# A change to a kernel

A Trainium2 kernel in Tile for eight cores. Each change is traced through the code before it is run; then its result is given, and at the end why.

## The inputs

From the reference program:

~~~python
kernel_name = 'mk_adj_ffn_d1_adj_r2_a5049e'
~~~

The reference program's inputs, by name, type and shape, before any split over the cores:

~~~text
x: bfloat16 [10000, 128]
adj: bfloat16 [10000, 10000]
L0_gnn_item_feat: bfloat16 [10000, 128]
L0_gnn_W_item: bfloat16 [128, 128]
L0_gnn_b_item: bfloat16 [128]
L0_gnn_W_user: bfloat16 [128, 128]
L0_gnn_b_user: bfloat16 [128]
L0_ffn_gate_w: bfloat16 [128, 8]
L0_ffn_gate_b: bfloat16 [8]
L0_ffn_W1: bfloat16 [8, 128, 256]
L0_ffn_b1: bfloat16 [8, 256]
L0_ffn_W2: bfloat16 [8, 256, 128]
L0_ffn_b2: bfloat16 [8, 128]
~~~

## The kernel

This version passes the check below.

~~~python
from concourse import bass, mybir
from concourse.kernels.custom_comms.operand import get_peer_info
from concourse.libnrt import ArmIdentity, PhysicalAddress
BF = mybir.dt.bfloat16
F32 = mybir.dt.float32
U32 = mybir.dt.uint32
ALU = mybir.AluOpType
ACT = mybir.ActivationFunctionType
ET = mybir.EngineType
NBLK = 10
ROWS = 1250
QC = 2500
NB = 40
FS = 320
FO = 32
NCH = 4
CB = NB // NCH
RANKS = list(range(8))
GROUPS = [(0, 4), (4, 7), (7, 9), (9, 10)]
PHYS = {ArmIdentity(k, n=128).logical: k for k in range(128)}
def route(logical):
    return get_peer_info(PhysicalAddress.from_phys(PHYS[logical]), PhysicalAddress.from_phys(PHYS[logical - logical % 8]))
def input_shard_spec():
    ax = ("core_a", "core_b", "hbm")
    return {"x": (ax, None), "adj": (ax, None)}
def kernel(tc, ins, outs):
    nc = tc.nc
    adj, x, feat = ins["adj"], ins["x"], ins["L0_gnn_item_feat"]
    out = outs[0]
    with (
        tc.sbuf_pool(name="const", bufs=1) as cp,
        tc.sbuf_pool(name="tr", bufs=2) as tp,
        tc.sbuf_pool(name="work", bufs=3) as wp,
        tc.sbuf_pool(name="work2", bufs=2) as wp2,
        tc.psum_pool(name="pagg", bufs=2) as pagg,
        tc.psum_pool(name="pmisc", bufs=1) as pm,
        tc.psum_pool(name="ph", bufs=2) as ph,
    ):
        nat = [cp.tile([128, 4, 4, 640], BF, name=f"nat{i}") for i in range(3)]
        F = cp.tile([128, NB, FS], BF, name="F")
        xs = cp.tile([128, NBLK, 128], BF, name="xs")
        w1 = cp.tile([128, 8, 256], BF, name="w1")
        w2 = cp.tile([128, 8, 2, 128], BF, name="w2")
        outb = cp.tile([128, NBLK, 128], BF, name="outb")
        every = cp.tile([128, 8, NBLK, 128], BF, name="every")
        xnT = cp.tile([128, NBLK, 128], BF, name="xnT")
        mv1 = cp.tile([128, NBLK, 2], F32, name="mv1")
        rs1 = cp.tile([128, NBLK], F32, name="rs1")
        b1 = cp.tile([128, 2, 8], F32, name="b1")
        sa = [cp.tile([128, 131], BF, name=f"sa{i}") for i in range(2)]
        cwp = [cp.tile([128, 128], BF, name=f"cwp{i}") for i in range(2)]
        y = pm.tile([128, 4, 128], F32, name="y")
        bank = lambda name: pm.tile([128, 512], F32, name=name)
        W = lambda name, shape, dt=F32: wp.tile(shape, dt, name=name)
        def load_adj(blk, ch):
            n = nat[blk % 3]
            c0 = ch * CB * 64
            w = min(CB * 64, QC - c0)
            for g in range(4):
                col = g * QC + c0
                if blk < 9:
                    nc.sync.dma_start(
                        out=n[g * 32:g * 32 + 32, ch, :, :w],
                        in_=adj[:1152, col:col + w].rearrange("(r j b) c -> b j r c", j=32, b=9)[blk])
                else:
                    base = adj[1152:, col:col + w]
                    nc.sync.dma_start(
                        out=n[g * 32:g * 32 + 26, ch, :, :w],
                        in_=bass.AP(base.tensor, base.offset, [[10000, 26], [24 * 10000, 4], [1, w]]))
        def load_feat(ch):
            b0 = ch * CB
            b1_ = min(b0 + CB, NB - 1)
            for g in range(4):
                src = feat[g * QC:(g + 1) * QC, :]
                nc.sync.dma_start(
                    out=F[g * 32:g * 32 + 32, b0:b1_, FO:FO + 256],
                    in_=src[b0 * 64:b1_ * 64, :].rearrange("(b i q) c -> i b (q c)", i=32, q=2))
                if ch == NCH - 1:
                    nc.sync.dma_start(
                        out=F[g * 32:g * 32 + 2, NB - 1, FO:FO + 256],
                        in_=src[39 * 64:, :].rearrange("(i q) c -> i (q c)", q=2))
        def small(name, shape, src):
            t = cp.tile(shape, BF, name=name)
            nc.gpsimd.dma_start(out=t[:], in_=src)
            return t
        Ts, Ps = {}, {}
        def transpose_unit(blk, ch):
            if ch == 0:
                Ts[blk] = tp.tile([128, NB, 4, 32], U32, name="T")
            n = nat[blk % 3][:].bitcast(U32)
            nc.vector.transpose(
                out=Ts[blk][:, ch * CB:(ch + 1) * CB].rearrange("p b r j -> p r b j"),
                in_=n[:, ch, :, :].rearrange("p r (b i) -> p r b i", i=32))
        def stream_unit(blk, b0, n_):
            if b0 == 0:
                Ps[blk] = pagg.tile([128, 512], F32, name="P")
            Tb = Ts[blk][:].rearrange("p b r j -> p b (r j)").bitcast(BF).rearrange("p b (u q) -> p b u q", q=2)
            for b in range(b0, b0 + n_):
                for q in range(2):
                    nc.tensor.matmul(
                        Ps[blk][:, q:q + 129], lhsT=Tb[:, b, :, q], rhs=F[:, b, FO - 1 + q * 129:FO - 1 + q * 129 + 129],
                        start=(b == 0 and q == 0), stop=(b == NB - 1 and q == 1), skip_group_check=True)
        prologue = tc.manual_schedule(engines={ET.PE, ET.DVE, ET.Activation, ET.Pool, ET.SP})
        prologue.__enter__()
        nc.vector.memset(F[:, NB - 1, :], 0.0)
        nc.vector.memset(F[:, :, FO - 1:FO], 1.0)
        nc.vector.memset(F[:, :, FO + 256:FO + 257], 1.0)
        warm = cp.tile([1, 8], F32, name="warm")
        nc.vector.memset(warm[:], 0.0)
        nc.scalar.activation(out=warm[:], in_=warm[:], func=ACT.Gelu)
        wi_n = cp.tile([128, 128], BF, name="wi_n")
        wu_n = cp.tile([128, 128], BF, name="wu_n")
        for ch in range(NCH):
            load_adj(0, ch)
            load_feat(ch)
            if ch == 0:
                nc.sync.dma_start(out=xs[:, :9, :], in_=x[:1152, :].rearrange("(p b) c -> p b c", b=9))
            if ch == 1:
                nc.sync.dma_start(out=wi_n[:], in_=ins["L0_gnn_W_item"][:, :])
                nc.sync.dma_start(out=wu_n[:], in_=ins["L0_gnn_W_user"][:, :])
        ones = cp.tile([128, 128], F32, name="ones")
        nc.vector.memset(ones[:], 1.0)
        nc.vector.memset(xs[:, 9, :], 0.0)
        wi_p = cp.tile([128, 2, 128], BF, name="wi_p")
        nc.vector.memset(wi_p[:], 0.0)
        gb8 = cp.tile([128, 8], BF, name="gb8")
        nc.vector.memset(gb8[:], 0.0)
        b2 = cp.tile([128, 128], BF, name="b2")
        nc.vector.memset(b2[:], 0.0)
        b1n = cp.tile([128, 256], BF, name="b1n")
        nc.vector.memset(b1n[:], 0.0)
        mhalf = cp.tile([128, NBLK], F32, name="mhalf")
        nc.vector.memset(mhalf[:], -0.5)
        nc.gpsimd.memset(nat[0][:, 3, :, QC - 1920:], 0.0)
        ident = cp.tile([128, 128], F32, name="ident")
        nc.gpsimd.affine_select(out=ident[:], in_=ones[:], pattern=[[-1, 128]], base=0,
                                channel_multiplier=1, compare_op=ALU.is_equal, fill=0.0)
        identb = cp.tile([128, 128], BF, name="identb")
        nc.scalar.copy(out=identb[:], in_=ident[:])
        row = lambda e: identb[:, e:e + 1].broadcast_to([128, 128])
        for r in range(4):
            nc.gpsimd.dma_start(out=xs[r * 32:r * 32 + 26, 9, :], in_=x[1152 + r * 24:1152 + r * 24 + 26, :])
        nc.gpsimd.dma_start(out=b1n[0:8, :], in_=ins["L0_ffn_b1"][:, :])
        nc.gpsimd.dma_start(out=wi_p[:, 0, 0:1], in_=ins["L0_gnn_b_item"][:, None])
        nc.gpsimd.dma_start(out=wi_p[:, 1, 126:127], in_=ins["L0_gnn_b_item"][:, None])
        nc.gpsimd.dma_start(out=wi_p[:, 1, 127:128], in_=ins["L0_gnn_b_user"][:, None])
        nc.gpsimd.dma_start(out=gb8[0:1, :], in_=ins["L0_ffn_gate_b"][None, :])
        gw_b = small("gw_b", [128, 8], ins["L0_ffn_gate_w"][:, :])
        nc.gpsimd.dma_start(out=b2[0:8, :], in_=ins["L0_ffn_b2"][:, :])
        for t in sa:
            nc.gpsimd.memset(t[:, 130:131], 1.0)
        for t in cwp:
            nc.gpsimd.memset(t[:], 0.0)
        for i in (1, 2):
            nc.gpsimd.memset(nat[i][:, 3, :, QC - 1920:], 0.0)
        wiT = cp.tile([128, 2, 128], BF, name="wiT")
        wuT = cp.tile([128, 128], BF, name="wuT")
        gw = cp.tile([128, 8], F32, name="gw")
        iota = cp.tile([128, 8], F32, name="iota")
        for ch in range(NCH):
            load_adj(1, ch)
        nc.sync.dma_start(out=w1[:], in_=ins["L0_ffn_W1"][:, :, :].rearrange("e d h -> d e h"))
        for ch in range(NCH):
            load_adj(2, ch)
        nc.sync.dma_start(out=w2[:], in_=ins["L0_ffn_W2"][:, :, :].rearrange("e (p k) d -> p e k d", k=2))
        def ln_stats(b0, b1_):
            for blk in range(b0, b1_):
                st = wp.tile([128, 6], F32, name="st1")
                nc.vector.bn_stats(out=st[:], in_=xs[:, blk, :])
                nc.vector.bn_aggr(out=mv1[:, blk, :], in_=st[:])
        def ln_x():
            for blk in range(NBLK):
                nc.vector.tensor_scalar(out=outb[:, blk, :], in0=xs[:, blk, :], scalar1=mv1[:, blk, 0:1],
                                        scalar2=rs1[:, blk:blk + 1], op0=ALU.subtract, op1=ALU.mult)
        def ln_xT(b0, b1_):
            ptb = bank("C")[:].bitcast(BF)
            for blk in range(b0, b1_):
                nc.tensor.transpose(ptb[:, (blk - b0) * 128:(blk - b0 + 1) * 128], outb[:, blk, :], identb[:])
            nc.scalar.copy(out=xnT[:, b0:b1_, :], in_=ptb[:, :(b1_ - b0) * 128])
        def setup_weights():
            ptb = bank("A")[:].bitcast(BF)
            nc.scalar.copy(out=wi_p[:, 0, 1:128], in_=wi_n[:, 0:127])
            nc.scalar.copy(out=wi_p[:, 1, 125:126], in_=wi_n[:, 127:128])
            for k in range(2):
                nc.tensor.transpose(ptb[:, k * 128:k * 128 + 128], wi_p[:, k, :], identb[:])
            nc.tensor.transpose(ptb[:, 256:384], wu_n[:], identb[:])
            for k in range(2):
                nc.tensor.transpose(ptb[:, 384 + 128 * k:512 + 128 * k], b1nv[:, k, :], identb[:])
            nc.scalar.copy(out=wiT[:].rearrange("p k c -> p (k c)"), in_=ptb[:, 0:256])
            nc.scalar.copy(out=wuT[:], in_=ptb[:, 256:384])
            nc.scalar.copy(out=b1[:], in_=ptb[:, 384:640].rearrange("p (k e) -> p k e", k=2)[:, :, 0:8])
            nc.scalar.mul(out=gb8[:], in_=gb8[:], mul=0.5)
            nc.scalar.mul(out=gw[:], in_=gw_b[:], mul=0.5)
        def rstd_x():
            nc.gpsimd.tensor_scalar(out=rs1[:], in0=mv1[:, :, 1], scalar1=1e-5, scalar2=None, op0=ALU.add)
            nc.gpsimd.tensor_tensor(out=rs1[:], in0=rs1[:], in1=mhalf[:], op=ALU.pow)
            for e in range(8):
                nc.gpsimd.memset(iota[:, e:e + 1], float(e))
        def prologue_step(g):
            if g == 0:
                ln_x()
            if g == 2:
                setup_weights()
            if g in (5, 6, 7):
                ln_xT((g - 5) * 4, min((g - 4) * 4, NBLK))
        b1nv = b1n[:].rearrange("e (p k) -> e k p", k=2)
        transpose_unit(0, 0)
        ln_stats(0, 8)
        transpose_unit(0, 1)
        ln_stats(8, 10)
        rstd_x()
        load_adj(3, 0)
        load_adj(3, 1)
        prologue.__exit__(None, None, None)
        w1v = w1[:].rearrange("d e (p k) -> d e k p", k=2)
        class Post:
            def __init__(self, blk):
                self.blk = blk
            def sums_out(self):
                nc.scalar.copy(out=sa[self.blk % 2][:, 0:130], in_=Ps[self.blk][:, 0:130])
            def sums_T(self):
                ptb = bank("A")[:].bitcast(BF)
                nc.tensor.transpose(ptb[:, 0:128], sa[self.blk % 2][:, 0:128], identb[:])
                nc.tensor.transpose(ptb[:, 128:256], sa[self.blk % 2][:, 3:131], identb[:])
                self.aT = W("aT", [128, 2, 128], BF)
                nc.scalar.copy(out=self.aT[:].rearrange("p k c -> p (k c)"), in_=ptb[:, 0:256])
            def gnn(self):
                self.p2 = bank("A")
                p2 = self.p2[:, 0:128]
                nc.tensor.matmul(p2, lhsT=xnT[:, self.blk, :], rhs=wuT[:], start=True, stop=False)
                for k in range(2):
                    nc.tensor.matmul(p2, lhsT=self.aT[:, k, :], rhs=wiT[:, k, :], start=False, stop=(k == 1))
            def resid(self):
                self.x1 = W("x1", [128, 128])
                nc.vector.scalar_tensor_tensor(out=self.x1[:], in0=self.p2[:, 0:128], scalar=0.0, in1=xs[:, self.blk, :],
                                               op0=ALU.max, op1=ALU.add)
            def stats(self):
                self.st = W("st", [128, 6])
                nc.vector.bn_stats(out=self.st[:], in_=self.x1[:])
            def aggr(self):
                self.mv = W("mv", [128, 2])
                nc.vector.bn_aggr(out=self.mv[:], in_=self.st[:])
            def rstd(self):
                self.rs = W("rs", [128, 1])
                nc.gpsimd.tensor_scalar(out=self.rs[:], in0=self.mv[:, 1:2], scalar1=1e-5, scalar2=None, op0=ALU.add)
                nc.gpsimd.tensor_tensor(out=self.rs[:], in0=self.rs[:], in1=mhalf[:, 0:1], op=ALU.pow)
            def norm(self):
                nm = W("nm", [128, 1])
                nc.gpsimd.tensor_scalar(out=nm[:], in0=self.mv[:, 0:1], scalar1=self.rs[:], scalar2=-1.0, op0=ALU.mult, op1=ALU.mult)
                self.xn = W("xn", [128, 128])
                nc.scalar.activation(out=self.xn[:], in_=self.x1[:], func=ACT.Identity, bias=nm[:], scale=self.rs[:])
            def norm_dve(self):
                self.xn = W("xn", [128, 128])
                nc.vector.tensor_scalar(out=self.xn[:], in0=self.x1[:], scalar1=self.mv[:, 0:1], scalar2=self.rs[:],
                                        op0=ALU.subtract, op1=ALU.mult)
            def norm_T(self, fast=False):
                p3 = bank("A")
                nc.tensor.transpose(p3[:, 0:128], self.xn[:], ident[:])
                self.nT = W("nT", [128, 128])
                self.nTb = W("nTb", [128, 128], BF)
                if fast:
                    nc.vector.tensor_copy(out=self.nTb[:], in_=p3[:, 0:128])
                    nc.scalar.copy(out=self.nT[:], in_=p3[:, 0:128])
                else:
                    nc.scalar.copy(out=self.nT[:], in_=p3[:, 0:128])
                    nc.gpsimd.tensor_copy(out=self.nTb[:], in_=self.nT[:])
            def gate(self):
                self.p4 = bank("B")
                nc.tensor.matmul(self.p4[:, 0:8], lhsT=row(0), rhs=gb8[:], start=True, stop=False)
                nc.tensor.matmul(self.p4[:, 0:8], lhsT=self.nT[:], rhs=gw[:], start=False, stop=True)
            def top(self):
                self.mx = W("mx", [128, 8])
                nc.vector.max(out=self.mx[:], in_=self.p4[:, 0:8])
            def top_i(self):
                self.ix = W("ix", [128, 8], U32)
                nc.vector.max_index(out=self.ix[:], in_max=self.mx[:], in_values=self.p4[:, 0:8])
            def tanh(self):
                self.th = W("th", [128, 8])
                nc.scalar.activation(out=self.th[:], in_=self.p4[:, 0:8], func=ACT.Tanh, scale=-1.0, bias=self.mx[:, 0:1])
            def mask(self, eng=None):
                eng = eng or nc.gpsimd
                ixf = W("ixf", [128, 2])
                eng.tensor_copy(out=ixf[:], in_=self.ix[:, 0:2])
                m0 = W("m0", [128, 8])
                eng.tensor_scalar(out=m0[:], in0=iota[:], scalar1=ixf[:, 0:1], scalar2=None, op0=ALU.is_equal)
                self.m = W("m1", [128, 8])
                eng.tensor_scalar(out=self.m[:], in0=iota[:], scalar1=ixf[:, 1:2], scalar2=None, op0=ALU.is_equal)
                eng.tensor_add(out=self.m[:], in0=self.m[:], in1=m0[:])
            def den(self):
                self.de = W("de", [128, 8])
                nc.vector.tensor_scalar(out=self.de[:], in0=self.th[:], scalar1=1.0, scalar2=None, op0=ALU.add)
            def den_r(self):
                nc.vector.reciprocal(out=self.de[:], in_=self.de[:])
            def exps(self):
                self.sm = W("sm", [128, 1])
                self.ex = W("ex", [128, 8])
                nc.vector.scalar_tensor_tensor(out=self.ex[:], in0=self.th[:], scalar=1.0, in1=self.de[:],
                                               op0=ALU.subtract, op1=ALU.mult, accum_out=self.sm[:])
            def sum_r(self):
                nc.vector.reciprocal(out=self.sm[:], in_=self.sm[:])
            def weights(self):
                self.cw = W("cw", [128, 8])
                nc.vector.scalar_tensor_tensor(out=self.cw[:], in0=self.ex[:], scalar=self.sm[:], in1=self.m[:],
                                               op0=ALU.mult, op1=ALU.mult)
            def weights_b(self, eng=None):
                (eng or nc.gpsimd).tensor_copy(out=cwp[self.blk % 2][:, 0:8], in_=self.cw[:])
            def weights_T(self, fast=False):
                ptb = bank("C")[:].bitcast(BF)
                nc.tensor.transpose(ptb[:, 0:128], cwp[self.blk % 2][:], identb[:])
                self.cT = W("cT", [128, 128], BF)
                if fast:
                    nc.vector.tensor_copy(out=self.cT[:], in_=ptb[:, 0:128])
                else:
                    nc.scalar.copy(out=self.cT[:], in_=ptb[:, 0:128])
            def bias2(self):
                self.p6 = bank("C")
                nc.tensor.matmul(self.p6[:, 0:128], lhsT=self.cT[:], rhs=b2[:], start=True, stop=True)
            def resid2(self):
                self.w = W("w", [128, 128])
                nc.vector.tensor_add(out=self.w[:], in0=self.p6[:, 0:128], in1=self.x1[:])
            def ffn1(self, e):
                if e == 0:
                    self.h1 = wp2.tile([128, 16, 128], BF, name="h1")
                hp = ph.tile([128, 4, 128], F32, name="hp")
                for k in range(2):
                    nc.tensor.matmul(hp[:, k, :], lhsT=w1v[:, e, k, :], rhs=self.nTb[:], start=True, stop=True)
                for k in range(2):
                    nc.scalar.activation(out=self.h1[:, 2 * e + k, :], in_=hp[:, k, :], func=ACT.Gelu, bias=b1[:, k, e:e + 1])
            def ffn1_bias(self, c4):
                hp = ph.tile([128, 4, 128], F32, name="hp")
                for k in range(4):
                    nc.tensor.matmul(hp[:, k, :], lhsT=b1nv[:, k % 2, :], rhs=row(c4 * 2 + k // 2),
                                     start=(k == 0), stop=False, skip_group_check=True)
                return hp
            def ffn1_pair(self, c4, hp):
                if c4 == 0:
                    self.h1 = wp2.tile([128, 16, 128], BF, name="h1")
                for k in range(4):
                    nc.tensor.matmul(hp[:, k, :], lhsT=w1v[:, c4 * 2 + k // 2, k % 2, :], rhs=self.nTb[:],
                                     start=False, stop=True, skip_group_check=True)
                nc.scalar.activation(out=self.h1[:, c4 * 4:c4 * 4 + 4, :], in_=hp[:], func=ACT.Gelu)
            def ffn2(self, e, yt=None):
                yt = yt or y
                for k in range(2):
                    nc.tensor.matmul(yt[:, e % 4, :], lhsT=self.h1[:, 2 * e + k, :], rhs=w2[:, e, k, :], start=(k == 0), stop=(k == 1))
            def scale(self, e):
                self.z = wp2.tile([128, 128], F32, name=f"z{e % 4}")
                nc.scalar.activation(out=self.z[:], in_=y[:, e % 4, :], func=ACT.Identity, scale=self.cw[:, e:e + 1])
                self.zs = getattr(self, "zs", []) + [self.z]
            def add(self, e):
                nc.gpsimd.tensor_add(out=self.zs[e][:], in0=self.zs[e][:], in1=self.zs[e - 1][:])
            def finish(self):
                nc.gpsimd.tensor_add(out=outb[:, self.blk, :], in0=self.zs[7][:], in1=self.w[:])
            def acc(self, e, yt=None):
                o = outb[:, self.blk, :] if e == 7 else self.w[:]
                nc.vector.scalar_tensor_tensor(out=o, in0=(yt or y)[:, e % 4, :], scalar=self.cw[:, e:e + 1], in1=self.w[:],
                                               op0=ALU.mult, op1=ALU.add)
            def op(self, o, part):
                if part == 0:
                    if 17 <= o < 25: self.scale(o - 17)
                    if 19 <= o < 26: self.add(o - 18)
                    if o == 26: self.finish()
                if part == 1:
                    if o == 0: self.sums_out()
                    if o == 1: self.sums_T()
                    if o == 2: self.gnn()
                    if o == 3: self.resid()
                    if o == 4: self.stats()
                    if o == 5:
                        self.aggr()
                        self.rstd()
                    if o == 7: self.norm()
                    if o == 8: self.norm_T()
                    if o == 9: self.gate()
                    if o == 10: self.top()
                    if o == 11:
                        self.top_i()
                        self.tanh()
                    if o == 12:
                        self.mask()
                        self.den()
                    if o == 13: self.den_r()
                    if o == 14: self.exps()
                    if o == 15: self.sum_r()
                    if o == 16:
                        self.weights()
                        self.weights_b()
                    if o == 17: self.weights_T()
                    if o == 18: self.bias2()
                    if o == 19: self.resid2()
                if part == 2:
                    if 9 <= o < 17: self.ffn1(o - 9)
                    if 16 <= o < 24: self.ffn2(o - 16)
        def send(i):
            b0, b1_ = GROUPS[i]
            for arm in tc.SwitchCoreId([ET.Pool], n=128):
                r = arm.logical % 8
                if r:
                    to = route(arm.logical)
                    cc.remote_dma(every[:, r, b0:b1_, :], outb[:, b0:b1_, :], remote_sem=cc.sems[i], pid=to.peer_pid,
                                  routing_id=to.peer_routing_id, dma_engine_mask=to.peer_dma_mask)
                else:
                    cc.wait_entry_barrier(synchronizes=[every[:, 0, b0:b1_, :]])
        def store(i):
            b0, b1_ = GROUPS[i]
            ranks = out[:, :].rearrange("(r i) c -> r i c", r=8)
            for arm in tc.SwitchCoreId([ET.Pool, ET.SP], n=128):
                if arm.logical % 8 == 0:
                    n = sum(route(arm.logical + q).peer_dma_mask.bit_count() for q in RANKS[1:])
                    cc.wait_inc(cc.sems[i], n, acquire=[every[:, 1:, b0:b1_, :]])
                    for r, src in ((slice(0, 1), outb[:].rearrange("p (o b) c -> p o b c", o=1)), (slice(1, 8), every[:, 1:])):
                        if b1_ <= 9:
                            nc.sync.dma_start(
                                out=ranks[r, :1152].rearrange("r (p b) c -> p r b c", b=9)[:, :, b0:b1_],
                                in_=src[:, :, b0:b1_, :])
                        else:
                            for g in range(4):
                                n_ = 24 if g < 3 else 26
                                nc.sync.dma_start(
                                    out=ranks[r, 1152 + 24 * g:1152 + 24 * g + n_].rearrange("r j c -> j r c"),
                                    in_=src[g * 32:g * 32 + n_, :, 9, :])
        posts = [Post(b) for b in range(NBLK)]
        with (
            tc.collective(replica_groups=[RANKS], shared_outs=[every[:]], sems=len(GROUPS)) as cc,
            tc.manual_schedule(engines={ET.PE, ET.DVE, ET.Activation, ET.Pool, ET.SP}),
        ):
            for g in range(8 * NBLK):
                k, sl = divmod(g, 8)
                stream_unit(k, sl * 5, 5)
                if g % 2 == 1 and g // 2 + 2 < NCH * NBLK:
                    n, ch = divmod(g // 2 + 2, NCH)
                    transpose_unit(n, ch)
                    if n + 3 < NBLK:
                        load_adj(n + 3, ch)
                if g < 8:
                    prologue_step(g)
                for part in range(3):
                    for b in range(max(k - 4, 0), k):
                        posts[b].op(g - 8 * (b + 1), part)
                if g == 59:
                    send(0)
                if g == 72:
                    store(0)
            p6, p7, p8, p9 = posts[6:]
            p9.sums_out()
            p8.norm_T(fast=True)
            p7.weights()
            p7.weights_b(nc.vector)
            for o in (24, 25, 26):
                p6.op(o, 0)
            p9.sums_T()
            p8.gate()
            p7.ffn1(7)
            hp = p8.ffn1_bias(0)
            p7.weights_T(fast=True)
            p8.ffn1_pair(0, hp)
            p9.gnn()
            p9.resid()
            send(1)
            for e in range(4):
                p7.ffn2(e)
            p8.top()
            p9.stats()
            p9.aggr()
            p9.rstd()
            p8.top_i()
            p8.tanh()
            p7.bias2()
            p7.resid2()
            hp = p8.ffn1_bias(1)
            p8.ffn1_pair(1, hp)
            p9.norm_dve()
            p8.mask()
            for e in range(4):
                p7.scale(e)
                if e:
                    p7.add(e)
            p8.den()
            p9.norm_T(fast=True)
            p8.den_r()
            p9.gate()
            p8.exps()
            hp = p8.ffn1_bias(2)
            p8.ffn1_pair(2, hp)
            p8.sum_r()
            hp = p8.ffn1_bias(3)
            p8.ffn1_pair(3, hp)
            p9.top()
            p8.weights()
            p9.top_i()
            p8.weights_b(nc.vector)
            p9.tanh()
            p9.mask()
            p8.weights_T(fast=True)
            hp = p9.ffn1_bias(0)
            p9.ffn1_pair(0, hp)
            p8.bias2()
            p9.den()
            for e in range(4, 8):
                p7.ffn2(e)
            for e in range(4, 8):
                p7.scale(e)
                p7.add(e)
            p7.finish()
            hp = p9.ffn1_bias(1)
            p9.ffn1_pair(1, hp)
            p8.resid2()
            p9.den_r()
            ya = pagg.tile([128, 4, 128], F32, name="P")
            for e in range(4):
                p8.ffn2(e, ya)
            for e in range(4):
                p8.acc(e, ya)
                if e == 1:
                    p9.exps()
                if e == 3:
                    p9.sum_r()
            hp = p9.ffn1_bias(2)
            p9.ffn1_pair(2, hp)
            for e in range(4, 8):
                p8.ffn2(e)
            p9.weights()
            p9.weights_b(nc.vector)
            hp = p9.ffn1_bias(3)
            p9.ffn1_pair(3, hp)
            p9.weights_T(fast=True)
            for e in range(4, 8):
                p8.acc(e)
            send(2)
            p9.bias2()
            p9.resid2()
            yb = pagg.tile([128, 4, 128], F32, name="P")
            for e in range(4):
                p9.ffn2(e, yb)
                p9.acc(e, yb)
            for e in range(4, 8):
                p9.ffn2(e)
                p9.acc(e)
            send(3)
            for i in (1, 2, 3):
                store(i)
~~~

## The check

Each version is built for the chip and then run in the instruction-level simulator with its race detector on. The run must end, and the outputs must be finite and agree with the reference within bounds. A version can fail by a data race, a semaphore race, a deadlock, NaN or inf, wrong values, a read of memory that it has not written, or a refusal by the build. The simulator fills memory that was never written with NaN and refuses most reads of bytes that still belong to an earlier tile. Tile gives a tile its slot at its first write; tiles of one tag take their slots in the order in which the code first writes them, while other ready work may be reordered; a deadlock over slots is found when the kernel is built. The race detector takes semaphore waits and drains, with what follows from them, as order. Queue order serves between TensorE's matmuls and transposes, except in the row-tile case below; on another engine it does not order a compute instruction's write after an earlier compute instruction's read, whatever the distance. It also counts as data races, when nothing orders them, two engines on one PSUM bank and 32-partition quadrant, reads included; two matmuls from different row tiles of one tiling mode into one bank and quadrant; and two Pool instructions in which different Q7 cores both read or both write the same 16 partitions, the cores being counted from each operand's start partition. A wait on an engine's compute instruction covers its earlier compute instructions. Most reads of SBUF or PSUM bytes last written under another tensor's name are refused, padding included.

## Change 1, to the kernel above

~~~diff
--- before.py
+++ after.py
@@ -49,7 +49,8 @@
         b1 = cp.tile([128, 2, 8], F32, name="b1")
         sa = [cp.tile([128, 131], BF, name=f"sa{i}") for i in range(2)]
         cwp = [cp.tile([128, 128], BF, name=f"cwp{i}") for i in range(2)]
-        y = pm.tile([128, 4, 128], F32, name="y")
+        ys = [pm.tile([128, 4, 128], F32, name=f"y{i}") for i in range(2)]
+        y = lambda e: ys[e % 2][:, e // 2 % 4, :]
         bank = lambda name: pm.tile([128, 512], F32, name=name)
         W = lambda name, shape, dt=F32: wp.tile(shape, dt, name=name)
         def load_adj(blk, ch):
@@ -265,7 +266,7 @@
                     nc.scalar.copy(out=self.nT[:], in_=p3[:, 0:128])
                     nc.gpsimd.tensor_copy(out=self.nTb[:], in_=self.nT[:])
             def gate(self):
-                self.p4 = bank("B")
+                self.p4 = bank("C")
                 nc.tensor.matmul(self.p4[:, 0:8], lhsT=row(0), rhs=gb8[:], start=True, stop=False)
                 nc.tensor.matmul(self.p4[:, 0:8], lhsT=self.nT[:], rhs=gw[:], start=False, stop=True)
             def top(self):
@@ -339,21 +340,20 @@
                     nc.tensor.matmul(hp[:, k, :], lhsT=w1v[:, c4 * 2 + k // 2, k % 2, :], rhs=self.nTb[:],
                                      start=False, stop=True, skip_group_check=True)
                 nc.scalar.activation(out=self.h1[:, c4 * 4:c4 * 4 + 4, :], in_=hp[:], func=ACT.Gelu)
-            def ffn2(self, e, yt=None):
-                yt = yt or y
+            def ffn2(self, e, y=y):
                 for k in range(2):
-                    nc.tensor.matmul(yt[:, e % 4, :], lhsT=self.h1[:, 2 * e + k, :], rhs=w2[:, e, k, :], start=(k == 0), stop=(k == 1))
+                    nc.tensor.matmul(y(e), lhsT=self.h1[:, 2 * e + k, :], rhs=w2[:, e, k, :], start=(k == 0), stop=(k == 1))
             def scale(self, e):
                 self.z = wp2.tile([128, 128], F32, name=f"z{e % 4}")
-                nc.scalar.activation(out=self.z[:], in_=y[:, e % 4, :], func=ACT.Identity, scale=self.cw[:, e:e + 1])
+                nc.scalar.activation(out=self.z[:], in_=y(e), func=ACT.Identity, scale=self.cw[:, e:e + 1])
                 self.zs = getattr(self, "zs", []) + [self.z]
             def add(self, e):
                 nc.gpsimd.tensor_add(out=self.zs[e][:], in0=self.zs[e][:], in1=self.zs[e - 1][:])
             def finish(self):
                 nc.gpsimd.tensor_add(out=outb[:, self.blk, :], in0=self.zs[7][:], in1=self.w[:])
-            def acc(self, e, yt=None):
+            def acc(self, e, y=y):
                 o = outb[:, self.blk, :] if e == 7 else self.w[:]
-                nc.vector.scalar_tensor_tensor(out=o, in0=(yt or y)[:, e % 4, :], scalar=self.cw[:, e:e + 1], in1=self.w[:],
+                nc.vector.scalar_tensor_tensor(out=o, in0=y(e), scalar=self.cw[:, e:e + 1], in1=self.w[:],
                                                op0=ALU.mult, op1=ALU.add)
             def op(self, o, part):
                 if part == 0:
@@ -385,9 +385,9 @@
                     if o == 16:
                         self.weights()
                         self.weights_b()
-                    if o == 17: self.weights_T()
-                    if o == 18: self.bias2()
-                    if o == 19: self.resid2()
+                    if o == 20: self.weights_T()
+                    if o == 21: self.bias2()
+                    if o == 22: self.resid2()
                 if part == 2:
                     if 9 <= o < 17: self.ffn1(o - 9)
                     if 16 <= o < 24: self.ffn2(o - 16)
@@ -426,6 +426,11 @@
         ):
             for g in range(8 * NBLK):
                 k, sl = divmod(g, 8)
+                def post(part):
+                    for b in range(max(k - 4, 0), k):
+                        posts[b].op(g - 8 * (b + 1), part)
+                post(0)
+                post(2)
                 stream_unit(k, sl * 5, 5)
                 if g % 2 == 1 and g // 2 + 2 < NCH * NBLK:
                     n, ch = divmod(g // 2 + 2, NCH)
@@ -434,9 +439,7 @@
                         load_adj(n + 3, ch)
                 if g < 8:
                     prologue_step(g)
-                for part in range(3):
-                    for b in range(max(k - 4, 0), k):
-                        posts[b].op(g - 8 * (b + 1), part)
+                post(1)
                 if g == 59:
                     send(0)
                 if g == 72:
@@ -507,6 +510,7 @@
             p8.resid2()
             p9.den_r()
             ya = pagg.tile([128, 4, 128], F32, name="P")
+            ya = (lambda t: lambda e: t[:, e % 4, :])(ya)
             for e in range(4):
                 p8.ffn2(e, ya)
             for e in range(4):
@@ -530,6 +534,7 @@
             p9.bias2()
             p9.resid2()
             yb = pagg.tile([128, 4, 128], F32, name="P")
+            yb = (lambda t: lambda e: t[:, e % 4, :])(yb)
             for e in range(4):
                 p9.ffn2(e, yb)
                 p9.acc(e, yb)
~~~

### Trace

1. The hunks in order.
 - `y` becomes two PSUM tiles, `y0` and `y1`, with `y(e)` = `ys[e % 2][:, e // 2 % 4, :]`.
 - `gate` takes tag "C" of `pm` in place of "B".
 - `ffn2`, `scale` and `acc` address their output as `y(e)`.
 - `weights_T`, `bias2`, `resid2` move from o = 17, 18, 19 to 20, 21, 22.
 - In the main loop parts 0 and 2 go before `stream_unit`, part 1 after it.
 - `ya` and `yb` become functions over their `pagg` tiles, twice the same wrapping.
 - The tail between `posts[6:]` and `p8.resid2()` has no hunk: old line 507 maps to new 510, just the +3 accumulated by then, so it is unchanged.

2. PSUM space. `pagg` takes 2 banks and `ph` 2. `pm` had y, A, B, C, and now has y0, y1, A, C, with no caller left for "B". The total is 8 banks of 2 KiB, exactly what there is.

3. Indexing of `y(e)`. e = 0 gives y0 column block 0, e = 1 gives y1 block 0, e = 2 gives y0 block 1, e = 7 gives y1 block 3. Eight experts have eight places. Each `ffn2` group is two matmuls issued back to back with `start=(k == 0)`; the clear touches only bits, by the Trainium skill's page on PSUM, so finished blocks in the same bank keep their data. The names resolve: `y=y` in the class body takes the kernel's lambda, and `scale` closes over it.

4. Does the new part order let a read precede its write? For one block, `ffn2(e)` is at o = 16 + e in part 2, `scale(e)` at o = 17 + e in part 0, so one trip later. `weights` at o = 16 in part 1 writes `cw` before `scale(0)` at o = 17. `norm_T` at o = 8 in part 1 writes `nTb` before `ffn1(0)` at o = 9. `scale(7)` of block b at o = 24 is in part 0, ahead of block b + 1's `ffn2(0)` in part 2 of the same trip, and that writes y(0), last read at o = 17. The order holds.

5. The later `resid2`. It reads `x1` at o = 22; the third next block asks for an `x1` slot at this block's o = 27, with 3 slots. `finish` reads `w` at o = 26. `cwp[b % 2]`, written at o = 16, is read at o = 20 and rewritten at o = 32. All three are in sequence.

6. Tag "C" in the steady loop, one slot. Block b + 1's `gate` at its o = 9 is block b's o = 17; its `top_i` and `tanh` at o = 11 are block b's o = 19. Block b's `weights_T` at 20 is therefore after the last read of that `p4`, and block b's `resid2` at 22 precedes the next gate at 25. In numbers for b = 3: block 4's gate at g = 49, tanh at 51, block 3's `weights_T` at 52, `bias2` at 53, `resid2` at 54, block 5's gate at 57. `ln_xT` uses C at g = 5 to 7, and the first gate is at g = 17. The shift by 3 is exactly what this loop needs.

7. State on leaving the loop at g = 79. Block 6 has o = 23, so its `resid2` (g = 78) is done; block 7 has o = 15, block 8 has o = 7. The last C tile is block 6's `p6`, written at g = 77 and read at g = 78. Block 7's gate was at g = 73 and its tanh at g = 75.

8. Tag "C" in the tail, which kept its order. The calls run:
 - `p8.gate()`: takes C, PE writes `p4` of block 8.
 - `p7.ffn1(7)`, `p8.ffn1_bias(0)`: use `ph` only.
 - `p7.weights_T(fast=True)`: `bank("C")` again, PE transposes into it, then `nc.vector.tensor_copy(out=self.cT[:], in_=ptb[:, 0:128])`.
 - later `p8.top()`, `p8.top_i()`, `p8.tanh()`: read block 8's `p4`.
 With "B" for the gate these were two banks. Now both are one tag with one slot. Can the second tile get the slot before `p8.top`, `p8.top_i` and `p8.tanh` have read the first? A tile's release depends on all its accessors, so it cannot.

9. Is there a schedule that lets the reads go first? The section stands under `tc.manual_schedule(engines={ET.PE, ET.DVE, ET.Activation, ET.Pool, ET.SP})`, taken here as keeping each engine's written order; the tail's hand interleaving rests on that. On VectorE the written order is: `cT` copy of `p7.weights_T`, then `p9.resid`, then `p8.top`, `p8.top_i`. The `cT` copy waits for the PE transpose; the transpose waits for the release of block 8's `p4`; that release waits for `p8.top`, which sits behind the `cT` copy on VectorE. The Trainium skill's page on PSUM states that the VectorE queue is strict FIFO, so `p8.top` cannot overtake. The cycle is closed.

10. Does TensorE offer an escape? Its transposes and matmuls start in program order, by that page, and anyway the blocked transpose is itself in the cycle. Nothing later on PE helps: `p8.ffn1_pair(0, hp)` and `p9.gnn` stand behind it.

11. Further C uses of the tail. `p7.bias2` follows `p8.tanh`, `p9.gate` follows `p7.resid2`, and `p9.top`, `p9.top_i`, `p9.tanh` all precede `p8.weights_T`. `p8.bias2` follows, with `p8.resid2` before `p9.weights_T`. Only the pair in step 8 crosses.

12. `ya` and `yb`: `t[:, e % 4, :]` over a `pagg` tile gives the same blocks as before, for e = 0 to 3. The default `y` serves e = 4 to 7 in y0 and y1 blocks 2 and 3, whose earlier readers, block 7's `scale(4..7)`, are written ahead of `p8.ffn2(4)`.

13. Weighing. The loop was retimed for the shared bank, but the tail still opens block 8's gate tile and then asks for the same slot before that tile's reads. With the written order kept, the wait cycle of step 9 occurs on every run and would be met at build, before any value is computed. If the build were free to move `p8.top`, `p8.top_i` and `p8.tanh` ahead of what waits for that transpose the kernel would get through, which the manual section speaks against. The forecast is a deadlock over the slot of tag "C".

Verdict before the run: it deadlocks (chance of passing: 4 in 100).

### Result

The version deadlocked.

~~~text
concourse.bass_interp.DeadlockException: Deadlock detected!
Tile C_2639 (needed by I-2640, InstMatmult from kernel.py::310) is waiting for a slot of tag 'C' (without tag= or offset=, a tile's tag is its name) of pool 'pmisc' (bufs=1); all of that tag's slots are held by C_2626.
If the tiles on a line above must be live at the same time, raise bufs= for their tag or give some of them another tag.
Core 0, ins I-2642, InstTensorCopy from kernel.py::313 deadlocked waiting for instruction I-2640, InstMatmult from kernel.py::310 to complete in instruction I-2642
Core 0, ins I-2644, InstMatmult from kernel.py::340 deadlocked waiting for instruction I-2640, InstMatmult from kernel.py::310 to start in instruction I-2644
Core 0, ins I-2645, InstMatmult from kernel.py::340 deadlocked waiting for instruction I-2644, InstMatmult from kernel.py::340 to start in instruction I-2645
Core 0, ins I-2646, InstMatmult from kernel.py::340 deadlocked waiting for instruction I-2644, InstMatmult from kernel.py::340 to start in instruction I-2646
Core 0, ins I-2648, InstActivation from kernel.py::342 deadlocked waiting for instruction I-2644, InstMatmult from kernel.py::340 to complete in instruction I-2648
Core 0, ins I-2648, InstActivation from kernel.py::342 deadlocked waiting for instruction I-2646, InstMatmult from /
~~~

## Trying a fix

Steps 8 and 9 found this fault. C_2639 is the tile of p7.weights_T, needed by the transpose I-2640 (line 310); C_2626 is block 8's gate tile. The copy I-2642 (line 313) waits for I-2640 ahead of p8.top. A repair can put p8's reads before that transpose, as the loop does.

~~~diff
--- before.py
+++ after.py
@@ -456,5 +456,4 @@
             p7.ffn1(7)
             hp = p8.ffn1_bias(0)
-            p7.weights_T(fast=True)
             p8.ffn1_pair(0, hp)
             p9.gnn()
@@ -469,4 +468,5 @@
             p8.top_i()
             p8.tanh()
+            p7.weights_T(fast=True)
             p7.bias2()
             p7.resid2()
~~~

The tail's C tiles now come as p8.gate, its three reads, p7.weights_T, p7.bias2, p7.resid2, p9.gate, so each slot request follows the previous tile's last read on every engine. Nothing between the old and new place reads p7.cT, and p7.scale needs only cw. PSUM stays at 8 banks. The remaining risk is a race or second wait hidden behind the deadlock, in the two y banks or the h1 slots; the written order shows none, so a pass is expected. Chance of passing: 90 in 100.

The patched version passed the check.

The pass confirms that, with block 8's gate opened first, putting its reads before `p7.weights_T` cures the deadlock, and it shows no fault hidden behind the deadlock. Of the reasons given before the run, "p7.scale needs only cw" is too short: `scale` also reads `y(e)`, but nothing that comes from `weights_T`. The patch cures the fault by reordering one call and undoes no line of the change. It gives up the early transpose of block 7's weights, which now waits for `p8.tanh`. Moving `p8.gate()` together with `p8.top()`, `p8.top_i()` and `p8.tanh()` behind `p7.resid2()`, with `p7.weights_T` left where it was, is another place to mend; the gate cannot move there alone, since those three read its `p4`. The patched version was not run on a chip.

## Why change 1 failed

The deciding rule comes from the code's `bufs=1` with one tag, the release of a slot after all accessors of its tile, and the written order under `manual_schedule`: every read of a tile has to be written before whatever makes its own engine wait for the next tile of that tag. Before the change `gate` had tag "B", so the gate tile and the `weights_T` tile did not share a slot.

On a chip. The build stops while the instructions are being ordered, so no program exists and nothing reaches a chip.

The trace in hindsight. The forecast was right, and by the true cause: steps 8 and 9 carry it and hold.

Step 1 has a slip: it says that `scale` and `acc` address their output as `y(e)`, but both read `y(e)` as an input, and only `ffn2` writes it. In step 6 "exactly what this loop needs" is loose: 3 is the least shift that clears the loop, and a shift of 4 would also put `resid2` at o = 23, before the next gate at 25. The loop numbers of steps 6 and 7 recount.

Step 11's "Only the pair in step 8 crosses" agrees with the pass, since the patch moved one call. Step 9 rested on a reading of `manual_schedule` "taken here as keeping each engine's written order"; the deadlock bears it out, as the reads of block 8's gate tile were not moved ahead. The trace named no second fault, and the run of the patched version met none.

To carry over. When a change gives two tiles one tag with one slot under a manual schedule, list every request for that tag in written order, in the unrolled tail as well as the loop. Check that each read of a tile is written, on its own engine, before anything that waits for the next tile of the tag, directly or through another engine. Writing all reads before the next request's first instruction is a simple way to be sure of it.
